# Rescheduling of the last two tiles on the tensor, scalar and vector engines of the two-stage gated attention and FFN kernel

A Trainium2 kernel in raw Bass, reviewed for correctness before it was run.

## The reference

~~~python
import numpy as np
import jax
import jax.numpy as jnp
def _softmax(x, axis=-1):
    return jax.nn.softmax(x, axis=axis)
def _gelu(x):
    return jax.nn.gelu(x, approximate=True)
def _silu(x):
    return jax.nn.silu(x)
def _sigmoid(x):
    return jax.nn.sigmoid(x)
def _layernorm(x, axis=-1, eps=1e-05):
    m = jnp.mean(x, axis=axis, keepdims=True)
    v = jnp.var(x, axis=axis, keepdims=True)
    return (x - m) / jnp.sqrt(v + eps)
def _scatter_add(tgt, idx, src, axis=0):
    return tgt.at[idx].add(src)
def _segment_sum(src, seg, n):
    return jax.ops.segment_sum(src, seg, n)
kernel_name = 'mk_flamingo_gated_d1_seqx_r2_99710b'
def setup_inputs(seed: int=0):
    np.random.seed(seed)
    _w = jnp.asarray
    def _rec_inputs():
        import jax
        import jax.numpy as jnp
        _rk = jax.random.key(seed)
        x = -0.000125 + 0.9999 * jax.random.normal(jax.random.fold_in(_rk, 1), (4, 2048, 512), jnp.float32)
        _lenS = 2048 - jax.random.randint(jax.random.fold_in(_rk, 7), (4,), 0, max(1, 2048 // 4) + 1, jnp.int32)
        _lenS2 = 77 - jax.random.randint(jax.random.fold_in(_rk, 8), (4,), 0, max(1, 77 // 4) + 1, jnp.int32)
        _ctx_1024P = jax.random.normal(jax.random.fold_in(_rk, 11), (4, 16, 512), jnp.float32)
        _ctx_1024c = jax.random.dirichlet(jax.random.fold_in(_rk, 511), 0.3 * jnp.ones((16,), jnp.float32), (4, 77))
        _ctx_1024t = jnp.einsum('bsk,bkd->bsd', _ctx_1024c, _ctx_1024P)
        _ctx_1024t = _ctx_1024t * jax.lax.rsqrt(jnp.mean(jnp.square(_ctx_1024t)) + 1e-12) * 0.953939
        ctx_1024 = 4.13588e-05 + 0.999923 * (_ctx_1024t + 0.3 * jax.random.normal(jax.random.fold_in(_rk, 611), (4, 77, 512), jnp.float32))
        _g = jax.random.normal(jax.random.fold_in(_rk, 9001), (2, 1), jnp.float32)
        _g = jnp.sign(_g) * jnp.maximum(jnp.abs(_g), 1.0) + (_g == 0) * 1.0
        g_xattn = _g[0]
        g_ffn = _g[1]
        return (x, ctx_1024, g_xattn, g_ffn)
    x, ctx_1024, g_xattn, g_ffn = _rec_inputs()
    def _L0_xattn_setup():
        import jax, jax.numpy as jnp
        import numpy as np
        key = jax.random.key(seed)
        k1, k2 = jax.random.split(key)
        hidden_states = jax.random.normal(k1, (8, 2048, 512), dtype=jnp.float32)
        visual_hidden_state = jax.random.normal(k2, (8, 512, 512), dtype=jnp.float32)
        return {'hidden_states': hidden_states, 'visual_hidden_state': visual_hidden_state}
    _L0_xattn_all = _L0_xattn_setup()
    _L0_xattn_in = {k: v for k, v in _L0_xattn_all.items() if k in ()}
    del _L0_xattn_all
    def _L0_ffn_setup():
        import jax, jax.numpy as jnp
        import numpy as np
        ALPHA = 1.0
        key = jax.random.key(seed)
        ks = jax.random.split(key, 7)
        B, S, IN, OUT = (8, 4096, 512, 512)
        RANK, DDIM, UDIM = (4, 100, 50)
        return {'hidden_states': jax.random.normal(ks[0], (B, S, IN), dtype=jnp.float32), 'W': jax.random.normal(ks[1], (OUT, IN), dtype=jnp.float32) * 0.02, 'b': jax.random.normal(ks[2], (OUT,), dtype=jnp.float32) * 0.02, 'lora_down': jax.random.normal(ks[3], (RANK, DDIM), dtype=jnp.float32) * 0.1, 'lora_up': jax.random.normal(ks[4], (UDIM, RANK), dtype=jnp.float32) * 0.1, 'down_aux': jax.random.normal(ks[5], (DDIM, IN), dtype=jnp.float32) * 0.03, 'up_aux': jax.random.normal(ks[6], (OUT, UDIM), dtype=jnp.float32) * 0.03}
    _L0_ffn_all = _L0_ffn_setup()
    _L0_ffn_in = {k: v for k, v in _L0_ffn_all.items() if k in ('W', 'b', 'lora_down', 'lora_up', 'down_aux', 'up_aux')}
    del _L0_ffn_all
    return {'x': x, 'ctx_1024': ctx_1024, 'g_xattn': g_xattn, 'g_ffn': g_ffn, 'L0_ffn_W': _L0_ffn_in['W'], 'L0_ffn_b': _L0_ffn_in['b'], 'L0_ffn_lora_down': _L0_ffn_in['lora_down'], 'L0_ffn_lora_up': _L0_ffn_in['lora_up'], 'L0_ffn_down_aux': _L0_ffn_in['down_aux'], 'L0_ffn_up_aux': _L0_ffn_in['up_aux']}
def reference(x, ctx_1024, g_xattn, g_ffn, L0_ffn_W, L0_ffn_b, L0_ffn_lora_down, L0_ffn_lora_up, L0_ffn_down_aux, L0_ffn_up_aux):
    import jax
    import jax.numpy as jnp
    def _L0_xattn_ref(hidden_states, visual_hidden_state):
        import jax, jax.numpy as jnp
        import numpy as np
        fusion_scores = jnp.einsum('bsd,bvd->bsv', hidden_states, visual_hidden_state)
        fusion_probs = jax.nn.softmax(fusion_scores, axis=-1)
        fusion_output = jnp.einsum('bsv,bvd->bsd', fusion_probs, visual_hidden_state)
        return fusion_output
    def _L0_ffn_ref(hidden_states, W, b, lora_down, lora_up, down_aux, up_aux):
        import jax, jax.numpy as jnp
        import numpy as np
        ALPHA = 1.0
        lilora_weight = up_aux @ (lora_up @ (lora_down @ down_aux))
        base = jnp.einsum('bsi,oi->bso', hidden_states, W) + b
        delta = jnp.einsum('bsi,oi->bso', hidden_states, lilora_weight)
        return base + ALPHA * delta
    x = x + jnp.tanh(g_xattn[0]) * _L0_xattn_ref(_layernorm(x, axis=-1), ctx_1024)
    x = x + jnp.tanh(g_ffn[0]) * _L0_ffn_ref(_layernorm(x, axis=-1), L0_ffn_W, L0_ffn_b, L0_ffn_lora_down, L0_ffn_lora_up, L0_ffn_down_aux, L0_ffn_up_aux)
    return x
_drawn_inputs = setup_inputs
def setup_inputs(seed=0):
    import zlib
    import numpy as np
    out = dict(_drawn_inputs(seed))
    spreads = {}
    factors = {'L0_ffn_b': 4.324,
     'L0_ffn_lora_down': 3.111,
     'L0_ffn_lora_up': 3.38,
     'L0_ffn_down_aux': 3.202,
     'L0_ffn_up_aux': 3.347}
    for name, (base, spread) in spreads.items():
        noise = np.random.default_rng([zlib.crc32(name.encode()), seed]).standard_normal(out[name].shape)
        drawn = base * np.exp(spread * noise) if base else spread * noise
        out[name] = jnp.asarray(drawn.astype(out[name].dtype))
    for name, factor in factors.items():
        out[name] = (out[name] * factor).astype(out[name].dtype)
    return out
~~~

## The kernel before

This version passed the check below.

~~~python
from contextlib import ExitStack
import concourse.bass as bass
from concourse import mybir
F32 = mybir.dt.float32
F32R = mybir.dt.float32r
ALU = mybir.AluOpType
ACT = mybir.ActivationFunctionType
AX = mybir.AxisListType
P = 128
EPS = 1e-5
XRING = 8
UNIT = 2
ORING = 4
TRING = 4
YRING = 3
def build_kernel(nc, x, xt_in, ctx_in, W, b_gates, low_in, low_out, out):
    B, S, D = x.shape
    V = ctx_in.shape[1]
    LR = low_in.shape[1] - D
    U = low_out.shape[0]
    LQ = 32
    KC = D // P
    TB = S // P
    T = B * TB
    HB = XRING
    STATS, ROWS, CENTRE, TURN, PRODUCT, TAKE, SWITCH = HB, HB + 1, HB + 2, HB + 3, HB + 4, HB + 5, 2 * HB - 1
    H = D // 2
    VP = V + 1
    Q = P // 2
    R = V - Q
    K0 = 96 + R
    DMAS = 5
    assert TB == 2 * HB and V + R <= 96 and D == 512
    x_units = x.rearrange("b (u p n) d -> (b u) p n d", p=P, n=UNIT)
    out_units = out.rearrange("b (u p n) d -> (b u) p n d", p=P, n=UNIT)
    with ExitStack() as stack:
        def sb(name, shape, dt=F32):
            return stack.enter_context(nc.sbuf_tensor(name, shape, dt))
        def ps(name, shape, dt=F32):
            return stack.enter_context(nc.psum_tensor(name, shape, dt))
        def sem(name):
            return stack.enter_context(nc.semaphore(name))
        ident = sb("ident", [P, P])
        b_row = sb("b_row", [P, D + 2])
        tg = sb("tg", [P, 2])
        half_neg = sb("half_neg", [P, 2])
        eps = sb("eps", [P, 2])
        bias_g = sb("bias_g", [P, D])
        low_in_sb = sb("low_in_sb", [low_in.shape[0], LR + D])
        low_out_sb = sb("low_out_sb", [U, LR + D])
        up_st = sb("up_st", [LR, D], F32R)
        dn_st = sb("dn_st", [LR, D], F32R)
        dn_bn = sb("dn_bn", [LR, 6])
        dn_mv = sb("dn_mv", [LR, 2])
        w_rows = sb("w_rows", [P, KC, D])
        w_cent = sb("w_cent", [P, KC, D])
        w_bn = sb("w_bn", [P, 2, 6])
        w_mv = sb("w_mv", [P, 2, 2])
        w_nmean = sb("w_nmean", [P, 2])
        wc = sb("wc", [P, KC, 2, D + VP], F32R)
        c_rows = sb("c_rows", [V, D])
        c_bn = sb("c_bn", [V, 6])
        c_mv = sb("c_mv", [V, 2])
        c_cent = sb("c_cent", [V, D])
        ct = sb("ct", [P, 2, KC, V], F32R)
        v_hi = sb("v_hi", [V, 2 * D], F32R)
        v_lo = sb("v_lo", [V, 2 * D], F32R)
        stacks = sb("stacks", [P, 2, 2, 2 * D], F32R)
        x_sb = sb("x_sb", [P, XRING, D])
        xt_raw = sb("xt_raw", [P, XRING // UNIT, UNIT, KC, P])
        xT = sb("xT", [P, TRING, 2, KC, P], F32R)
        bn = sb("bn", [P, 2, 6])
        stat = sb("stat", [P, 4, 3])
        stat_eps = sb("stat_eps", [P, 4, 2])
        rs = sb("rs", [P, 4, 2])
        s_max = sb("s_max", [P, 2])
        neg_max = sb("neg_max", [P, 2])
        expd = sb("expd", [P, 2, Q + V])
        e_sum = sb("e_sum", [P, 2])
        e_inv = sb("e_inv", [P, 2])
        p_ext = sb("p_ext", [P, 2, 2 * V])
        pT = sb("pT", [P, 2, 2, P], F32R)
        x1 = sb("x1", [P, 2, D])
        x1_sum = sb("x1_sum", [P, 2])
        x1_nmean = sb("x1_nmean", [P, 2])
        squares = sb("squares", [P, D])
        x1_bias = sb("x1_bias", [P, 4, D])
        o_sb = sb("o_sb", [P, ORING, D])
        y_ps = ps("y_ps", [P, YRING, 2, D])
        a_ps = ps("a_ps", [P, D])
        c_ps = ps("c_ps", [P, D])
        ct_ps = c_ps[:, 0:KC * V].rearrange("p (c v) -> p c v", c=KC)
        def y_half(k, h):
            return y_ps[:, k % YRING, h, :]
        def y_both(k):
            return y_ps[:, k % YRING, :, 0:H]
        def scores(k):
            return y_half(k, 1)[:, H:H + V]
        def p_transposed(k):
            return y_half(k, 0)[:, H:H + P]
        def twice(k):
            e = expd[:, k % 2, 0:1]
            return bass.AP(tensor=e.tensor, offset=e.offset, ap=[e.ap[0], [Q, 2], [1, V]])
        def cw_ps(n):
            return a_ps[0:V, :] if n == 0 else c_ps[0:V, :]
        def w_bank(c):
            return y_ps[:, 1 + c // 2, c % 2, :]
        ld_x = [sem(f"ld_x{i}") for i in range(XRING // UNIT)]
        st_o = [sem(f"st_o{i}") for i in range(ORING // UNIT)]
        ld_w = [sem(f"ld_w{i}") for i in range(2)]
        ld_b, ld_gates, ld_in, ld_out, ld_ctx = (sem(n) for n in ("ld_b", "ld_gates", "ld_in", "ld_out", "ld_ctx"))
        zeroed, ident_ok, tg_ok, biasg_ok = (sem(n) for n in ("zeroed", "ident_ok", "tg_ok", "biasg_ok"))
        low_mm, dn_own, dn_ok, up_hi_ok, up_ok = (sem(n) for n in ("low_mm", "dn_own", "dn_ok", "up_hi_ok", "up_ok"))
        w_centred = [sem(f"w_centred{i}") for i in range(2)]
        w_own, w_nmean_ok, w_tr, w_hi_ok, w_lo_ok = (sem(n) for n in ("w_own", "w_nmean_ok", "w_tr", "w_hi_ok", "w_lo_ok"))
        c_own, c_centred, c_tr, ct_hi_ok, ct_lo_ok = (sem(n) for n in ("c_own", "c_centred", "c_tr", "ct_hi_ok", "ct_lo_ok"))
        c_cols, cw_mm, v_hi_ok, v_lo_ok = (sem(n) for n in ("c_cols", "cw_mm", "v_hi_ok", "v_lo_ok"))
        stacked = [sem(f"stacked{i}") for i in range(2)]
        ld_xt = [sem(f"ld_xt{i}") for i in range(XRING // UNIT)]
        xh_ready, xl_ready, x_done = (sem(n) for n in ("xh_ready", "xl_ready", "x_done"))
        bn_ok, mv_ready, rs_own, rs_ready = (sem(n) for n in ("bn_ok", "mv_ready", "rs_own", "rs_ready"))
        max_own, nmax_ready, exp_done, inv_ready, p_ready = (
            sem(n) for n in ("max_own", "nmax_ready", "exp_done", "inv_ready", "p_ready"))
        expd_ok = sem("expd_ok")
        s_ready, pt_ready, pT_hi, pT_lo, a_ready, y_ready = (
            sem(n) for n in ("s_ready", "pt_ready", "pT_hi", "pT_lo", "a_ready", "y_ready"))
        last_x1b_ready = sem("last_x1b_ready")
        x1_ready, nmean_ready, var1_ready, x1b_ready, out_ready = (
            sem(n) for n in ("x1_ready", "nmean_ready", "var1_ready", "x1b_ready", "out_ready"))
        def all_tiles(step, prep):
            for t in range(T + 1):
                step(t, t)
                if t % TB >= HB and t < T - TB:
                    prep(t // TB + 1, t % TB)
        def switches(t, k):
            return t % TB == k and t < T - TB
        def real(t):
            return 0 <= t < T
        def first(t, n):
            return t < n
        def x_landed(eng, t, k):
            eng.wait_ge(ld_x[k % XRING // UNIT], 16 * (unit_turn(t, k, XRING) + 1))
        def xt_landed(eng, t, k):
            eng.wait_ge(ld_xt[k % XRING // UNIT], 16 * (unit_turn(t, k, XRING) + 1))
        def unit_turn(t, k, ring):
            return t // ring
        block = stack.enter_context(nc.Block())
        def load_w(eng, half):
            eng.dma_start(w_rows[:, 2 * half:2 * half + 2, :],
                          W.rearrange("(c p) d -> p c d", p=P)[:, 2 * half:2 * half + 2, :]).then_inc(ld_w[half], 16)
        @block.sync
        def _(sp):
            def load_x(u, slot):
                sp.dma_start(x_sb[:, UNIT * slot:UNIT * slot + UNIT, :],
                             x_units[u:u + 1].rearrange("o p n d -> p (o n) d")).then_inc(ld_x[slot], 16)
            def load_xt(u, slot):
                sp.dma_start(xt_raw[:, slot:slot + 1, :, :, :].rearrange("p o n c r -> p (o n c r)"),
                             xt_in[u:u + 1].rearrange("o p e -> p (o e)")).then_inc(ld_xt[slot], 16)
            def load_ctx(n):
                sp.dma_start(c_rows[:, :], ctx_in[n:n + 1].rearrange("o v d -> (o v) d")).then_inc(ld_ctx, 16)
            def stack_rows(n, part):
                if n == 0:
                    sp.wait_ge(zeroed, 1)
                else:
                    sp.wait_ge(y_ready, TB * n - (HB if part == 0 else 0))
                sp.wait_ge(v_hi_ok, 2 * n + 2)
                hi, lo, to = v_hi[:, :].bitcast(F32), v_lo[:, :].bitcast(F32), stacks[:, part, :, :].bitcast(F32)
                for rows, source in ((to[0:V, 0, :], hi), (to[96:K0, 0, :], hi[Q:V, :]), (to[0:Q, 1, :], hi[0:Q, :])):
                    sp.dma_start(rows, source).then_inc(stacked[part], 16)
                sp.wait_ge(v_lo_ok, 2 * n + 2)
                for rows, source in ((to[V:V + R, 0, :], lo[Q:V, :]), (to[Q:P, 1, :], lo[0:Q, :])):
                    sp.dma_start(rows, source).then_inc(stacked[part], 16)
            def unit(u):
                o, i, later = u % (ORING // UNIT), u % (XRING // UNIT), u + XRING // UNIT
                sp.wait_ge(out_ready, UNIT * u + UNIT)
                sp.dma_start(out_units[u].rearrange("p n d -> p (n d)"),
                             o_sb[:, UNIT * o:UNIT * o + UNIT, :].rearrange("p n d -> p (n d)")).then_inc(st_o[o], 16)
                if later < T // UNIT:
                    load_x(later, i)
                    sp.wait_ge(xl_ready, UNIT * u + UNIT)
                    load_xt(later, i)
            sp.dma_start(low_in_sb[:, :], low_in).then_inc(ld_in, 16)
            sp.dma_start(low_out_sb[:, :], low_out).then_inc(ld_out, 16)
            load_w(sp, 1)
            load_xt(0, 0)
            load_x(0, 0)
            for u in range(1, XRING // UNIT):
                load_xt(u, u)
                load_x(u, u)
            for part in range(2):
                stack_rows(0, part)
            NU = TB // UNIT
            for u in range(B * NU - 1):
                n, k = u // NU, u % NU
                if n < B - 1:
                    if k == 1:
                        sp.wait_ge(v_lo_ok, 2 * n + 2)
                        load_ctx(n + 1)
                    if k >= NU - 2:
                        stack_rows(n + 1, k - (NU - 2))
                unit(u)
            for n in range(UNIT):
                t = T - UNIT + n
                sp.wait_ge(out_ready, t + 1)
                sp.dma_start(out_units[T // UNIT - 1][:, n, :], o_sb[:, t % ORING, :]).then_inc(st_o[-1], 16)
            for i, s in enumerate(st_o):
                sp.wait_ge(s, 16 * (T // ORING) + (16 * (UNIT - 1) if i == len(st_o) - 1 else 0))
        @block.gpsimd
        def _(pool):
            pool.memset(ident[:, :], 0.0).then_inc(ident_ok, 1)
            pool.memset(half_neg[:, :], -0.5).then_inc(ident_ok, 1)
            pool.memset(eps[:, :], EPS).then_inc(ident_ok, 1)
            pool.wait_ge(ident_ok, 3)
            pool.affine_select(out=ident[:, :], in_=ident[:, :], compare_op=ALU.not_equal, fill=1.0,
                               base=0, pattern=[[-1, P]], channel_multiplier=1).then_inc(ident_ok, 1)
            pool.memset(stacks[:, :, 0, :].bitcast(F32), 0.0).then_inc(zeroed, 1)
            pool.memset(wc[:, :, :, D + V:D + VP].bitcast(F32), 0.0).then_inc(zeroed, 1)
            def x_lo(t, k):
                pool.wait_ge(xh_ready, t + 1)
                pool.tensor_tensor(xT[:, k % TRING, 1, :, :], xt_raw[:, k % XRING // UNIT, k % UNIT, :, :],
                                   xT[:, k % TRING, 0, :, :].bitcast(F32), ALU.subtract).then_inc(xl_ready, 1)
            def step(t, k):
                if real(t - 1) and real(t):
                    j, q = (k - 1) % 2, (k - 1) % 4
                    if first(t - 1, 1):
                        pool.wait_ge(biasg_ok, 1)
                    pool.wait_ge(x1_ready, t)
                    if not first(t, 5):
                        pool.wait_ge(out_ready, t - 4)
                    pool.tensor_tensor(x1_bias[:, q, :], x1[:, j, :], bias_g[:, :], ALU.add).then_inc(x1b_ready, 1)
                if not real(t):
                    if real(t + 2):
                        x_lo(t + 2, k + 2)
                q, a, b = (k + 2) % 4, 0 if real(t + 2) else 1, 2 if real(t - 1) else 1
                if real(t - 1):
                    pool.wait_ge(var1_ready, t)
                if real(t + 2):
                    pool.wait_ge(mv_ready, t + 3)
                pool.tensor_tensor(stat_eps[:, q, a:b], stat[:, q, 1 + a:1 + b], eps[:, a:b], ALU.add).then_inc(rs_own, 1)
                pool.wait_ge(rs_own, t + 3)
                pool.tensor_tensor(rs[:, q, a:b], stat_eps[:, q, a:b], half_neg[:, a:b], ALU.pow).then_inc(rs_ready, 1)
                if real(t) and real(t + 2):
                    x_lo(t + 2, k + 2)
            def prep(n, k):
                pass
            for k in (-2, -1):
                step(k, k)
            all_tiles(step, prep)
        @block.scalar
        def _(act):
            load_w(act, 0)
            act.dma_start(c_rows[:, :], ctx_in[0]).then_inc(ld_ctx, 16)
            act.dma_start(b_row[:, D:D + 2], b_gates[D:D + 2].partition_broadcast(P)).then_inc(ld_gates, 16)
            act.dma_start(b_row[:, 0:D], b_gates[0:D].partition_broadcast(P)).then_inc(ld_b, 16)
            def ctx_rows_hi(n):
                act.wait_ge(ld_ctx, 16 * n + 16)
                if n == 0:
                    act.wait_ge(tg_ok, 1)
                else:
                    for s in stacked:
                        act.wait_ge(s, 16 * DMAS * n)
                act.activation(v_hi[:, 0:D], c_rows[:, :], ACT.Copy, scale=tg[0:V, 0:1]).then_inc(v_hi_ok, 1)
            def ctx_product_hi(n):
                act.wait_ge(cw_mm, n + 1)
                act.activation(v_hi[:, D:2 * D], cw_ps(n), ACT.Copy, scale=tg[0:V, 0:1]).then_inc(v_hi_ok, 1)
            def prep(n, k):
                if k == TURN:
                    act.wait_ge(c_tr, n + 1)
                    act.activation(ct[:, 0, :, :], ct_ps, ACT.Copy).then_inc(ct_hi_ok, 1)
            def ctx_columns(n):
                if n == 0:
                    act.wait_ge(zeroed, 2)
                else:
                    act.wait_ge(s_ready, TB * n)
                act.wait_ge(ct_lo_ok, n + 1)
                for part in range(2):
                    act.activation(wc[:, :, part, D:D + V], ct[:, part, :, :].bitcast(F32), ACT.Copy).then_inc(c_cols, 1)
            def x_hi(t, k):
                xt_landed(act, t, k)
                if not first(t, TRING):
                    act.wait_ge(x_done, t - TRING + 1)
                act.activation(xT[:, k % TRING, 0, :, :], xt_raw[:, k % XRING // UNIT, k % UNIT, :, :], ACT.Copy)\
                    .then_inc(xh_ready, 1)
            def p_hi(t, k):
                act.wait_ge(pt_ready, t + 1)
                act.activation(pT[0:96, k % 2, 0, :], p_transposed(k)[0:96, :], ACT.Copy).then_inc(pT_hi, 1)
                act.activation(pT[Q:P, k % 2, 1, :], p_transposed(k)[0:Q, :], ACT.Copy).then_inc(pT_hi, 1)
            def exponents(t, k):
                j = k % 2
                act.wait_ge(nmax_ready, t + 1)
                if first(t, 1):
                    act.wait_ge(expd_ok, 1)
                act.activation(expd[:, j, 0:V], scores(k), ACT.Exp, bias=neg_max[:, j:j + 1],
                               scale=rs[:, k % 4, 0:1], accum_out=e_sum[:, j:j + 1]).then_inc(exp_done, 1)
            def probabilities(t, k):
                j = k % 2
                act.wait_ge(inv_ready, t + 1)
                act.activation(p_ext[:, j, :].rearrange("p (a v) -> p a v", a=2), twice(k), ACT.Copy,
                               scale=e_inv[:, j:j + 1]).then_inc(p_ready, 1)
            def variance(t, k):
                s = (k + 3) % 4
                act.wait_ge(nmean_ready, t + 1)
                act.activation(squares[:, :], x1[:, k % 2, :], ACT.Square, bias=x1_nmean[:, k % 2:k % 2 + 1],
                               scale=D ** -0.5, accum_out=stat[:, s, 2:3]).then_inc(var1_ready, 1)
            def step(t, k):
                if real(t - 1):
                    p_hi(t - 1, k - 1)
                if switches(t, SWITCH):
                    ctx_columns(t // TB + 1)
                if real(t):
                    exponents(t, k)
                if real(t + 2):
                    x_hi(t + 2, k + 2)
                if real(t):
                    probabilities(t, k)
                if real(t - 1):
                    variance(t - 1, k - 1)
                if switches(t, STATS):
                    ctx_rows_hi(t // TB + 1)
                if switches(t, TAKE):
                    ctx_product_hi(t // TB + 1)
            act.wait_ge(ld_gates, 16)
            act.activation(tg[:, :], b_row[:, D:D + 2], ACT.Tanh).then_inc(tg_ok, 1)
            act.wait_ge(ld_w[1], 16)
            for i in range(2):
                act.activation(w_cent[:, 2 + i, :], w_rows[:, 2 + i, :], ACT.Copy, scale=-1.0 / D,
                               accum_out=w_nmean[:, i:i + 1]).then_inc(w_nmean_ok, 1)
            act.wait_ge(low_mm, 2)
            act.activation(up_st[:, :], c_ps[0:LR, :], ACT.Copy).then_inc(up_hi_ok, 1)
            for i in range(2):
                act.wait_ge(w_nmean_ok, i + 1)
                act.activation(w_cent[:, 2 + i, :], w_rows[:, 2 + i, :], ACT.Identity, bias=w_nmean[:, i:i + 1])\
                    .then_inc(w_centred[1], 1)
            for k in (0, 1):
                x_hi(k, k)
            act.wait_ge(tg_ok, 1)
            for c in range(KC):
                act.wait_ge(w_tr, c + 1)
                act.activation(wc[:, c, 0, 0:D], w_bank(c), ACT.Copy, scale=tg[:, 1:2]).then_inc(w_hi_ok, 1)
                if c == 0:
                    prep(0, TURN)
            ctx_rows_hi(0)
            ctx_columns(0)
            ctx_product_hi(0)
            act.wait_ge(ld_b, 16)
            act.activation(bias_g[:, :], b_row[:, 0:D], ACT.Copy, scale=tg[:, 1:2]).then_inc(biasg_ok, 1)
            all_tiles(step, prep)
        @block.tensor
        def _(pe):
            pe.wait_ge(ld_in, 16)
            pe.matmul(a_ps[0:LR, :], low_in_sb[:, 0:LR], low_in_sb[:, LR:LR + D], start=True, stop=True)\
                .then_inc(low_mm, 1)
            pe.wait_ge(ld_out, 16)
            pe.matmul(c_ps[0:LR, :], low_out_sb[:, 0:LR], low_out_sb[:, LR:LR + D], start=True, stop=True)\
                .then_inc(low_mm, 1)
            def prep(n, k):
                if k == TURN:
                    pe.wait_ge(c_centred, n + 1)
                    if n == 0:
                        pe.wait_ge(up_ok, 1)
                    else:
                        pe.wait_ge(v_lo_ok, 2 * n)
                    for c in range(KC):
                        mm = pe.transpose(ct_ps[:, c, :], c_cent[:, c * P:(c + 1) * P], ident[0:V, 0:V])
                    mm.then_inc(c_tr, 1)
                if k == PRODUCT:
                    pe.wait_ge(ct_hi_ok, n + 1)
                    if n:
                        pe.wait_ge(ct_lo_ok, n + 1)
                    m = 0
                    for c in range(KC):
                        for lhs, rhs in ((0, 0), (0, 1), (1, 0)):
                            if n == 0 and lhs == 1 and c == 0:
                                pe.wait_ge(ct_lo_ok, 1)
                            if n == 0 and lhs == 0:
                                pe.wait_ge(w_lo_ok if rhs else w_hi_ok, c + 1)
                            mm = pe.matmul(cw_ps(n), ct[:, lhs, c, :], wc[:, c, rhs, 0:D],
                                           start=(m == 0), stop=(m == 3 * KC - 1))
                            m += 1
                    mm.then_inc(cw_mm, 1)
            def x_product(t, k, h, chunks):
                n = H if h == 0 else H + VP
                for c in chunks:
                    for part, w in ((0, 0), (0, 1), (1, 0)):
                        mm = pe.matmul(y_half(k, h)[:, 0:n], xT[:, k % TRING, part, c, :], wc[:, c, w, h * H:h * H + n],
                                       start=(c == 0 and part == 0 and w == 0),
                                       stop=(c == KC - 1 and part == 1), skip_group_check=True)
                if chunks[-1] == KC - 1:
                    mm.then_inc(s_ready if h == 1 else x_done, 1)
            def p_transpose(t, k):
                pe.wait_ge(p_ready, t + 1)
                pe.matmul(p_transposed(k)[0:96, :], p_ext[:, k % 2, 0:96], ident[:, :],
                          is_transpose=True, start=False, stop=True, skip_group_check=True).then_inc(pt_ready, 1)
            def p_product(t, k):
                pe.wait_ge(pT_hi, 2 * t + 2)
                pe.wait_ge(pT_lo, 2 * t + 2)
                pair = k % TB // HB
                if k % HB == 0:
                    pe.wait_ge(stacked[pair], 16 * DMAS * (t // TB + 1))
                if not first(t, 1):
                    pe.wait_ge(x1_ready, t)
                rows = (K0, P)
                for s in range(2):
                    mm = pe.matmul(a_ps[:, :], pT[0:rows[s], k % 2, s, :], stacks[0:rows[s], pair, s, 0:D],
                                   start=(s == 0), stop=(s == 1))
                mm.then_inc(a_ready, 1)
                for h in (1, 0):
                    for s in range(2):
                        mm = pe.matmul(y_half(k, h)[:, 0:H], pT[0:rows[s], k % 2, s, :],
                                       stacks[0:rows[s], pair, s, D + h * H:D + (h + 1) * H],
                                       start=False, stop=(s == 1), skip_group_check=True)
                mm.then_inc(y_ready, 1)
            def step(t, k):
                if real(t):
                    pe.wait_ge(xl_ready, t + 1)
                    if not first(t, YRING):
                        pe.wait_ge(out_ready, t - YRING + 1)
                    if k % TB == 0:
                        pe.wait_ge(c_cols, 2 * (t // TB) + 2)
                    x_product(t, k, 1, range(0, 1))
                if real(t - 1):
                    p_transpose(t - 1, k - 1)
                if real(t):
                    x_product(t, k, 1, range(1, KC))
                    x_product(t, k, 0, range(0, KC // 2))
                if real(t - 1):
                    p_product(t - 1, k - 1)
                if real(t):
                    x_product(t, k, 0, range(KC // 2, KC))
            def w_transposes(half):
                for i in range(2):
                    pe.wait_ge(w_centred[half], i + 1)
                    o = 2 * half + i
                    for c in range(KC):
                        pe.matmul(w_bank(c)[:, o * P:(o + 1) * P], w_cent[:, o, c * P:(c + 1) * P], ident[:, :],
                                  is_transpose=True, start=(o == 0), stop=False, skip_group_check=True)
            pe.wait_ge(ident_ok, 4)
            w_transposes(0)
            w_transposes(1)
            pe.wait_ge(dn_ok, 1)
            pe.wait_ge(up_ok, 1)
            for c in range(KC):
                pe.matmul(w_bank(c), dn_st[:, c * P:(c + 1) * P], up_st[:, :], start=False, stop=True,
                          skip_group_check=True).then_inc(w_tr, 1)
            prep(0, TURN)
            prep(0, PRODUCT)
            all_tiles(step, prep)
        @block.vector
        def _(dve):
            dve.memset(expd[:, :, :], 0.0).then_inc(expd_ok, 1)
            def ctx_rows_lo(n):
                dve.wait_ge(c_own, 2 * n + 1)
                dve.wait_ge(v_hi_ok, 2 * n + 1)
                dve.scalar_tensor_tensor(out=v_lo[:, 0:D], in0=c_rows[:, :], scalar=tg[0:V, 0:1],
                                         in1=v_hi[:, 0:D].bitcast(F32), op0=ALU.mult, op1=ALU.subtract)\
                    .then_inc(v_lo_ok, 1)
            def ctx_mean(n):
                dve.bn_aggr(c_mv[:, :], c_bn[:, :]).then_inc(c_own, 1)
            def prep(n, k):
                if k == STATS:
                    dve.wait_ge(ld_ctx, 16 * n + 16)
                    dve.bn_stats(c_bn[:, :], c_rows[:, :]).then_inc(c_own, 1)
                if k == ROWS:
                    ctx_rows_lo(n)
                    ctx_mean(n)
                if k == CENTRE:
                    dve.wait_ge(c_own, 2 * n + 2)
                    dve.tensor_scalar(c_cent[:, :], c_rows[:, :], c_mv[:, 0:1], None, ALU.subtract)\
                        .then_inc(c_centred, 1)
                if k == TURN:
                    dve.wait_ge(ct_hi_ok, n + 1)
                    dve.tensor_tensor(ct[:, 1, :, :], ct_ps, ct[:, 0, :, :].bitcast(F32), ALU.subtract)\
                        .then_inc(ct_lo_ok, 1)
                if k == TAKE:
                    dve.wait_ge(v_hi_ok, 2 * n + 2)
                    dve.scalar_tensor_tensor(out=v_lo[:, D:2 * D], in0=cw_ps(n), scalar=tg[0:V, 0:1],
                                             in1=v_hi[:, D:2 * D].bitcast(F32), op0=ALU.mult, op1=ALU.subtract)\
                        .then_inc(v_lo_ok, 1)
            def row_stats(t, k):
                x_landed(dve, t, k)
                dve.bn_stats(bn[:, k % 2, :], x_sb[:, k % XRING, :]).then_inc(bn_ok, 1)
                dve.wait_ge(bn_ok, t + 1)
                dve.bn_aggr(stat[:, k % 4, 0:2], bn[:, k % 2, :]).then_inc(mv_ready, 1)
            def maxima(t, k):
                j = k % 2
                dve.wait_ge(s_ready, t + 1)
                dve.reduce_max(s_max[:, j:j + 1], scores(k), AX.X).then_inc(max_own, 1)
                dve.wait_ge(max_own, t + 1)
                dve.wait_ge(rs_ready, t + 1)
                dve.tensor_scalar(neg_max[:, j:j + 1], s_max[:, j:j + 1], rs[:, k % 4, 0:1], -1.0,
                                  ALU.mult, ALU.mult).then_inc(nmax_ready, 1)
            def x1_rows(t, k):
                j = k % 2
                dve.wait_ge(a_ready, t + 1)
                if not first(t, 2):
                    dve.wait_ge(var1_ready, t - 1)
                    dve.wait_ge(x1b_ready, t - 1)
                dve.scalar_tensor_tensor(out=x1[:, j, :], in0=a_ps[:, :], scalar=1.0, in1=x_sb[:, k % XRING, :],
                                         op0=ALU.mult, op1=ALU.add, accum_out=x1_sum[:, j:j + 1])\
                    .then_inc(x1_ready, 1)
            def x1_mean(t, k):
                j = k % 2
                dve.wait_ge(x1_ready, t + 1)
                dve.tensor_scalar(x1_nmean[:, j:j + 1], x1_sum[:, j:j + 1], -D ** -1.5, None, ALU.mult)\
                    .then_inc(nmean_ready, 1)
            def inverse(t, k):
                j = k % 2
                dve.wait_ge(exp_done, t + 1)
                dve.reciprocal(e_inv[:, j:j + 1], e_sum[:, j:j + 1]).then_inc(inv_ready, 1)
            def p_lo(t, k):
                j, r = k % 2, p_transposed(k)
                dve.wait_ge(pT_hi, 2 * t + 1)
                dve.tensor_tensor(pT[96:K0, j, 0, :], r[Q:V, :], pT[Q:V, j, 0, :].bitcast(F32), ALU.subtract)\
                    .then_inc(pT_lo, 1)
                dve.wait_ge(pT_hi, 2 * t + 2)
                dve.tensor_tensor(pT[0:Q, j, 1, :], r[0:Q, :], pT[0:Q, j, 0, :].bitcast(F32), ALU.subtract)\
                    .then_inc(pT_lo, 1)
            def output(t, k):
                q = k % 4
                dve.wait_ge(y_ready, t + 1)
                dve.wait_ge(rs_ready, t + 4)
                if t == T - 1:
                    dve.wait_ge(last_x1b_ready, 1)
                else:
                    dve.wait_ge(x1b_ready, t + 1)
                if not first(t, ORING):
                    dve.wait_ge(st_o[q // UNIT], 16 * unit_turn(t, k, ORING))
                dve.scalar_tensor_tensor(out=o_sb[:, q, :].rearrange("p (h d) -> p h d", h=2), in0=y_both(k),
                                         scalar=rs[:, (k + 3) % 4, 1:2],
                                         in1=x1_bias[:, q, :].rearrange("p (h d) -> p h d", h=2),
                                         op0=ALU.mult, op1=ALU.add).then_inc(out_ready, 1)
            def step(t, k):
                if real(t):
                    maxima(t, k)
                if real(t - 2):
                    output(t - 2, k - 2)
                if real(t):
                    inverse(t, k)
                if real(t - 1):
                    x1_rows(t - 1, k - 1)
                    x1_mean(t - 1, k - 1)
                if real(t + 2):
                    row_stats(t + 2, k + 2)
                if not real(t):
                    dve.tensor_tensor(x1_bias[:, (k - 1) % 4, :], x1[:, (k - 1) % 2, :], bias_g[:, :], ALU.add)\
                        .then_inc(last_x1b_ready, 1)
                if real(t):
                    p_lo(t, k)
                else:
                    output(t - 1, k - 1)
            dve.wait_ge(ld_w[0], 16)
            for c in range(2):
                dve.bn_stats(w_bn[:, c, :], w_rows[:, c, :]).then_inc(w_own, 1)
            for c in range(2):
                dve.wait_ge(w_own, c + 1)
                dve.bn_aggr(w_mv[:, c, :], w_bn[:, c, :]).then_inc(w_own, 1)
            for c in range(2):
                dve.wait_ge(w_own, 2 + c + 1)
                dve.tensor_scalar(w_cent[:, c, :], w_rows[:, c, :], w_mv[:, c, 0:1], None, ALU.subtract)\
                    .then_inc(w_centred[0], 1)
            dve.wait_ge(low_mm, 1)
            dve.bn_stats(dn_bn[:, :], a_ps[0:LR, :]).then_inc(dn_own, 1)
            dve.wait_ge(dn_own, 1)
            dve.bn_aggr(dn_mv[:, :], dn_bn[:, :]).then_inc(dn_own, 1)
            dve.wait_ge(dn_own, 2)
            dve.tensor_scalar(dn_st[:, :], a_ps[0:LR, :], dn_mv[:, 0:1], None, ALU.subtract).then_inc(dn_own, 1)
            dve.wait_ge(dn_own, 3)
            dve.scalar_tensor_tensor(out=dn_st[2 * LQ:LR, :], in0=a_ps[2 * LQ:LR, :], scalar=dn_mv[2 * LQ:LR, 0:1],
                                     in1=dn_st[2 * LQ:LR, :].bitcast(F32), op0=ALU.subtract, op1=ALU.subtract)\
                .then_inc(dn_ok, 1)
            dve.wait_ge(up_hi_ok, 1)
            dve.tensor_tensor(up_st[LQ:2 * LQ, :], c_ps[LQ:2 * LQ, :], up_st[LQ:2 * LQ, :].bitcast(F32),
                              ALU.subtract).then_inc(up_ok, 1)
            prep(0, STATS)
            dve.wait_ge(c_own, 1)
            ctx_mean(0)
            prep(0, CENTRE)
            dve.wait_ge(tg_ok, 1)
            for c in range(KC):
                dve.wait_ge(w_hi_ok, c + 1)
                dve.scalar_tensor_tensor(out=wc[:, c, 1, 0:D], in0=w_bank(c), scalar=tg[:, 1:2],
                                         in1=wc[:, c, 0, 0:D].bitcast(F32), op0=ALU.mult, op1=ALU.subtract)\
                    .then_inc(w_lo_ok, 1)
                if c == 0:
                    prep(0, TURN)
            ctx_rows_lo(0)
            row_stats(0, 0)
            prep(0, TAKE)
            row_stats(1, 1)
            all_tiles(step, prep)
def kernel(x, ctx_1024, g_xattn, g_ffn, L0_ffn_W, L0_ffn_b, L0_ffn_lora_down, L0_ffn_lora_up,
           L0_ffn_down_aux, L0_ffn_up_aux):
    import numpy as np
    import concourse.bacc as bacc
    from concourse.bass_utils import run_bass_kernel_spmd
    nc = bacc.Bacc("TRN2", target_bir_lowering=False, num_devices=1)
    def thrice(a):
        wide = np.zeros((a.shape[0], 64 + a.shape[1]), a.dtype)
        for q in range(3):
            wide[:, 32 * q:32 * q + a.shape[1]] = a
        return wide
    b, n, d = x.shape
    xt = np.reshape(x, (b * n // (UNIT * 128), 128, UNIT, d // 128, 128))
    xt = np.reshape(np.transpose(xt, (0, 4, 2, 3, 1)), (b * n // (UNIT * 128), 128, UNIT * d))
    ins = {
        "x": x, "xt": xt, "ctx": ctx_1024, "w": L0_ffn_W,
        "b_gates": np.concatenate([L0_ffn_b, g_xattn, g_ffn]),
        "low_in": np.concatenate([thrice(np.transpose(L0_ffn_lora_down)), L0_ffn_down_aux], axis=1),
        "low_out": np.concatenate([thrice(L0_ffn_lora_up), np.transpose(L0_ffn_up_aux)], axis=1),
    }
    arrays, args = {}, []
    for name, a in ins.items():
        arrays[f"in_{name}"] = np.ascontiguousarray(a)
        args.append(nc.dram_tensor(f"in_{name}", arrays[f"in_{name}"].shape, mybir.dt.from_np(arrays[f"in_{name}"].dtype),
                                   kind="ExternalInput").ap())
    out = nc.dram_tensor("out", x.shape, F32, kind="ExternalOutput").ap()
    build_kernel(nc, *args, out)
    r = run_bass_kernel_spmd(nc, [arrays], core_ids=[0])
    return r.results[0]["out"]
~~~

## The change

The change shortens the tail of the pipeline, where no further tile exists to fill the tensor engine's waits. Half of the second-to-last tile's h=0 product is held back, and most of the last tile's h=0 product is moved past its own transpose, so the tensor engine has work while the scalar and vector engines build `pT`. On the scalar and vector engines `variance(T-2)`, `output(T-3)` and `output(T-2)` move behind steps of the last tile, so that the critical chain runs first. The arithmetic and the order of each accumulation are meant to stay the same.

~~~diff
--- before.py
+++ after.py
@@ -126,10 +126,10 @@
             sem(n) for n in ("s_ready", "pt_ready", "pT_hi", "pT_lo", "a_ready", "y_ready"))
         last_x1b_ready = sem("last_x1b_ready")
         x1_ready, nmean_ready, var1_ready, x1b_ready, out_ready = (
             sem(n) for n in ("x1_ready", "nmean_ready", "var1_ready", "x1b_ready", "out_ready"))
-        def all_tiles(step, prep):
-            for t in range(T + 1):
+        def all_tiles(step, prep, until=T + 1):
+            for t in range(until):
                 step(t, t)
                 if t % TB >= HB and t < T - TB:
                     prep(t // TB + 1, t % TB)
         def switches(t, k):
@@ -304,17 +304,19 @@
                                scale=D ** -0.5, accum_out=stat[:, s, 2:3]).then_inc(var1_ready, 1)
             def step(t, k):
                 if real(t - 1):
                     p_hi(t - 1, k - 1)
+                if t == T:
+                    variance(t - 2, k - 2)
                 if switches(t, SWITCH):
                     ctx_columns(t // TB + 1)
                 if real(t):
                     exponents(t, k)
                 if real(t + 2):
                     x_hi(t + 2, k + 2)
                 if real(t):
                     probabilities(t, k)
-                if real(t - 1):
+                if real(t - 1) and t != T - 1:
                     variance(t - 1, k - 1)
                 if switches(t, STATS):
                     ctx_rows_hi(t // TB + 1)
                 if switches(t, TAKE):
@@ -424,10 +426,23 @@
                     x_product(t, k, 1, range(1, KC))
                     x_product(t, k, 0, range(0, KC // 2))
                 if real(t - 1):
                     p_product(t - 1, k - 1)
-                if real(t):
+                if real(t) and t != T - 2:
                     x_product(t, k, 0, range(KC // 2, KC))
+            def last_two():
+                a, b = T - 2, T - 1
+                pe.wait_ge(xl_ready, b + 1)
+                pe.wait_ge(out_ready, b - YRING + 1)
+                x_product(b, b, 1, range(0, KC // 2))
+                p_transpose(a, a)
+                x_product(b, b, 1, range(KC // 2, KC))
+                x_product(a, a, 0, range(KC // 2, KC))
+                p_product(a, a)
+                x_product(b, b, 0, range(0, 1))
+                p_transpose(b, b)
+                x_product(b, b, 0, range(1, KC))
+                p_product(b, b)
             def w_transposes(half):
                 for i in range(2):
                     pe.wait_ge(w_centred[half], i + 1)
                     o = 2 * half + i
@@ -443,9 +458,10 @@
                 pe.matmul(w_bank(c), dn_st[:, c * P:(c + 1) * P], up_st[:, :], start=False, stop=True,
                           skip_group_check=True).then_inc(w_tr, 1)
             prep(0, TURN)
             prep(0, PRODUCT)
-            all_tiles(step, prep)
+            all_tiles(step, prep, T - 1)
+            last_two()
         @block.vector
         def _(dve):
             dve.memset(expd[:, :, :], 0.0).then_inc(expd_ok, 1)
             def ctx_rows_lo(n):
@@ -531,9 +547,9 @@
                                          op0=ALU.mult, op1=ALU.add).then_inc(out_ready, 1)
             def step(t, k):
                 if real(t):
                     maxima(t, k)
-                if real(t - 2):
+                if real(t - 2) and t < T - 1:
                     output(t - 2, k - 2)
                 if real(t):
                     inverse(t, k)
                 if real(t - 1):
@@ -545,9 +561,11 @@
                     dve.tensor_tensor(x1_bias[:, (k - 1) % 4, :], x1[:, (k - 1) % 2, :], bias_g[:, :], ALU.add)\
                         .then_inc(last_x1b_ready, 1)
                 if real(t):
                     p_lo(t, k)
-                else:
+                if t >= T - 1:
+                    output(t - 2, k - 2)
+                if t == T:
                     output(t - 1, k - 1)
             dve.wait_ge(ld_w[0], 16)
             for c in range(2):
                 dve.bn_stats(w_bn[:, c, :], w_rows[:, c, :]).then_inc(w_own, 1)
~~~

## The check

The check is the build for the chip, then a run in the instruction-level simulator with its race detector on. The run must end, and the outputs must be finite and agree with the reference within bounds. The ways it can end:

A. it passes
B. a data race: two accesses to the same memory (SBUF, PSUM or DRAM) that nothing orders, a PSUM bank conflict among them
C. a semaphore race: a wait that different increments can meet, or an increment or clear that is not ordered with a wait and can change what the wait sees
D. deadlock or hang: instructions wait on each other for ever, whether the build finds the cycle, the simulator stops, or the run times out
E. NaN or inf turns up in an output or on the way
F. wrong values: finite, but they differ from the reference by more than the check allows
G. a read of memory that was never written or still holds another tile's data, or an access out of bounds
H. the build refuses the kernel: no space, an operand or instruction that the hardware rules do not allow, or a check of the builder such as low-precision accumulation
I. the chip stops the program with an error

## The review, before the run

Constants: T=64, TB=16, YRING=3, ORING=TRING=4, KC=4, H=256, so a=62 and b=63.

**PSUM banks, the main risk.** `p_transposed(k)` is `y_half(k, 0)[:, H:H + P]`. It lies in the same 2 KiB bank as the h=0 product, which occupies columns 0:256 of `y_half(k, 0)`.

In the old order, all of `x_product(t-1, 0)` was issued before `p_transpose(t-1)`. The next PE write to that bank was in `p_product(t-1)`, behind `pe.wait_ge(pT_hi, 2 * t + 2)` and the matching `pT_lo` wait. PE therefore never wrote the bank while ACT (`p_hi`) or DVE (`p_lo`) read it.

`last_two` breaks this twice.
- After `p_transpose(a, a)`, `x_product(a, a, 0, range(KC // 2, KC))` writes bank `y_half(62, 0)` on all 128 partitions. `p_hi(62)` and `p_lo(62)` read columns 256:384 of that bank after `pt_ready` reaches 63. Only six matmuls lie between, with no wait.
- After `p_transpose(b, b)`, `x_product(b, b, 0, range(1, KC))` issues nine matmuls at once into `y_half(63, 0)`. ACT enters `p_hi(63)` as soon as `pt_ready` reaches 64, because `variance(62)` was moved behind it. At N=256 the nine take about 1 µs, so the overlap is certain in time as well as unordered.

The columns are disjoint, but the bank and quadrants are the same. The Trainium skill's PSUM page says a TensorE write against a ScalarE or VectorE access to one bank × quadrant is a collision even at disjoint columns.

The old code respects this rule. In `p_lo`, the second wait, `dve.wait_ge(pT_hi, 2 * t + 2)`, has no data reason. It only keeps DVE's read of `r[0:Q]` away from ACT's second read of the same partitions. The first `p_lo` read uses partitions 64:77 while ACT may be on 0:64, which are other quadrants.

**`squares`.** `variance(62)` and `variance(63)` now run back to back in ACT step 64. Formerly DVE's `output(62)`, through `rs_ready` and `var1_ready`, preceded `x1_rows(63)` and so ordered the two writes. Now only ACT program order does. This is a smaller doubt, since it is the same engine and a scratch destination.

**Written bits.** `x_product(63, 0)` chunk 0 carries `start=True` and precedes `p_transpose(63)`. Tile 62's start is in step 62. Both transposes find clear bits and overwrite, and later chunks use `start=False`. Values are safe.

**Deadlock.**
- PE waits for `out_ready` 61. `output(60)` still runs in DVE step 62, because 62 < T-1.
- `p_product(62)` needs `pT_lo` 126 from DVE step 62 and `x1_ready` 62. Both are available.
- `output(61)` needs `rs_ready` 65, from Pool step 62 after `var1_ready` 62. `variance(61)` stays in ACT step 62.
- `output(62)` needs `rs_ready` 66, so `var1_ready` 63. `variance(62)` follows `p_hi(63)`, which needs only PE and the already issued `probabilities(63)`.
- `x1_rows(63)` needs `var1_ready` 62 and `x1b_ready` 62. Both are met.

No cycle appears.

**Counts.** `s_ready` and `x_done` each still reach 64 in tile order. `out_ready` is raised for 61, 62, 63 in order, so the stores are right. `until=T - 1` stops PE's loop after t=62, and no context prep is lost because `t < T - TB` guards it.

**Reuse.** Delayed `output(61)` reads ring slot 1, which PE no longer writes. `xT` slot 2, `x1[0]`, `stat[:, 1, 2]` and `rs[:, 0, 1]` have no later writer that reaches them early.

**Shapes, dtypes, numerics.** Operands are unchanged; only the issue order of the same instructions moves.

Least trusted place: `x_product(b, b, 0, range(1, KC))` directly behind `p_transpose(b, b)`, with its twin for tile a next.

A 19%, B 74%, C 1%, D 1%, E 1%, F 1%, G 1%, H 1%, I 1%.

Forecast: B.

## The result

The version failed with a data race.

~~~text
PsumBankConflict: PSUM bank conflict (core 0): Activation READ(y_ps) and the earlier PE WRITE(y_ps) both use PSUM bank 4, partitions 0-31, and nothing orders them: the earlier instruction is PE instruction #2045 and engine Activation is only synchronized with PE instructions through #2033. Two engines may not access one 2048-byte PSUM bank within the same 32-partition quadrant at the same time, reads included and whether or not their bytes overlap (here partitions 0-127 on PE and 0-95 on Activation): the bank is one single-ported RAM per partition and the hardware does not arbitrate. On trn2 the NEFF runs to completion and NRT reports TRAINIUM_NC_ERROR_TYPE_PSUM_COLLISION (NRT_EXEC_COMPLETED_WITH_ERR, code 1004), a colliding read can return corrupted data and a colliding Activation or DVE write is mostly dropped; measured for every pairing of a PE write, an Activation read or write and a DVE read or write in one block, clean across quadrants and across banks. Order the two with a semaphore wait, or put them on different banks. (neuron-cc's scheduler fences such pairs, in a pass concourse does not run; Tile serializes the accesses to each PSUM bank.)
Prior Instruction I-4243 :  PE Matmult out=[dt.float32@y_ps_set+2048:[[3072, 128], [1, 256]]] in=[dt.float32r@wc_set+3540:[[4720, 128], [1, 256]], dt.float32r@xT_set+2944:[[4096, 128], [1, 128]]] start_tensor_calc=False stop_tensor_calc=True tile_size=(128, 128) tile_position=(0, 0)  update:S[x_done]++1
Current Instruction I-1766 : ACT Activation wait:S[pt_ready]>=63 out=[dt.float32r@pT_set:[[512, 96], [1, 128]]] in=[dt.float32@y_ps_set+2304:[[3072, 96], [1, 128]], 0, 1, 0] func=ActivationFunctionType.Copy  update:S[pT_hi]++1
~~~

## The repair

A later version passed the same check. Against the failing version:

~~~diff
--- before.py
+++ after.py
@@ -83,7 +83,7 @@
         x1 = sb("x1", [P, 2, D])
         x1_sum = sb("x1_sum", [P, 2])
         x1_nmean = sb("x1_nmean", [P, 2])
-        squares = sb("squares", [P, D])
+        squares = sb("squares", [P, 2, D])
         x1_bias = sb("x1_bias", [P, 4, D])
         o_sb = sb("o_sb", [P, ORING, D])
         y_ps = ps("y_ps", [P, YRING, 2, D])
@@ -97,6 +97,8 @@
         def scores(k):
             return y_half(k, 1)[:, H:H + V]
         def p_transposed(k):
+            if k >= T - 2:
+                return c_ps[:, (k - T + 2) * P:(k - T + 3) * P]
             return y_half(k, 0)[:, H:H + P]
         def twice(k):
             e = expd[:, k % 2, 0:1]
@@ -300,7 +302,7 @@
             def variance(t, k):
                 s = (k + 3) % 4
                 act.wait_ge(nmean_ready, t + 1)
-                act.activation(squares[:, :], x1[:, k % 2, :], ACT.Square, bias=x1_nmean[:, k % 2:k % 2 + 1],
+                act.activation(squares[:, k % 2, :], x1[:, k % 2, :], ACT.Square, bias=x1_nmean[:, k % 2:k % 2 + 1],
                                scale=D ** -0.5, accum_out=stat[:, s, 2:3]).then_inc(var1_ready, 1)
             def step(t, k):
                 if real(t - 1):
@@ -392,7 +394,7 @@
             def p_transpose(t, k):
                 pe.wait_ge(p_ready, t + 1)
                 pe.matmul(p_transposed(k)[0:96, :], p_ext[:, k % 2, 0:96], ident[:, :],
-                          is_transpose=True, start=False, stop=True, skip_group_check=True).then_inc(pt_ready, 1)
+                          is_transpose=True, start=(t >= T - 2), stop=True, skip_group_check=True).then_inc(pt_ready, 1)
             def p_product(t, k):
                 pe.wait_ge(pT_hi, 2 * t + 2)
                 pe.wait_ge(pT_lo, 2 * t + 2)
~~~

## Which parts matter

Each of these was run through the same check:

- only the part of the repair at lines 86 to 86 (from `squares = sb("squares", [P, D])`) of the failing version: was refused by the build ("AssertionError: activation free size mismatch: AP[0] has 1024 elements per partition, AP[1] has 512 elements per partition /   line 349, in _: all_tiles(step, prep) /   line 132, in all_tiles: step(t, t)")
- only the part of the repair at lines 100 to 100 (from `return y_half(k, 0)[:, H:H + P]`) of the failing version: failed with a data race ("RaceCondition: Single-core race (core 0) / WRITE(squares) without proper synchronization with prior op WRITE(squares) which is Activation instruction #418, but this WRITE is only synchronized with Activation instructions through #417. / Prior Instruction I-1776 : ACT Activation wait:S[nmean_ready]>=63 out=[dt.float32@squares_set:[[512, 128], [1, 512]], dt.float32@stat_set+5:[[12, 128], [1, 1]]] in=[dt.float32@x1_set:[[1024, 128], [1, 512]], dt.float32@x1_nmean_set:[[2, 128], [1, 1]], 0.04419417382415922, 0] func=ActivationFunctionType.Square  update:S[va")
- only the part of the repair at lines 303 to 303 (from `act.activation(squares[:, :], x1[:, k % 2, :], ACT.Square, bias=x1_nme`) of the failing version: was refused by the build ("IndexError: too many indices for AP: access pattern is 2-dimensional, but 3 were indexed /   line 349, in _: all_tiles(step, prep) /   line 132, in all_tiles: step(t, t)")
- the repair without its part at lines 86 to 86 (from `squares = sb("squares", [P, D])`) of the failing version: was refused by the build ("IndexError: too many indices for AP: access pattern is 2-dimensional, but 3 were indexed /   line 351, in _: all_tiles(step, prep) /   line 134, in all_tiles: step(t, t)")
- the repair without its part at lines 303 to 303 (from `act.activation(squares[:, :], x1[:, k % 2, :], ACT.Square, bias=x1_nme`) of the failing version: was refused by the build ("AssertionError: activation free size mismatch: AP[0] has 1024 elements per partition, AP[1] has 512 elements per partition /   line 351, in _: all_tiles(step, prep) /   line 134, in all_tiles: step(t, t)")
- the repair without its part at lines 395 to 395 (from `is_transpose=True, start=False, stop=True, skip_group_check=True).then`) of the failing version: gave wrong values ("output 0 (4, 2048, 512): relative error 3.823e+00 (under 2e-2 is asked for); farthest at (3, 1936, 49): 612.1001586914062 for 0.33761608600616455")

## Why

**The bank.** `p_transposed(k)` was `y_half(k, 0)[:, H:H + P]`, in the same PSUM bank as tile k's h=0 product (columns 0:256). Before the change, every h=0 chunk of a tile was issued before its transpose. The next PE write to that bank came in `p_product`, behind the waits on `pT_hi` and `pT_lo`, so PE stayed out of the bank while ACT and DVE read it.

`last_two` puts h=0 chunks after the transpose, with no wait in front of them:

~~~python
p_transpose(a, a)
x_product(b, b, 1, range(KC // 2, KC))
x_product(a, a, 0, range(KC // 2, KC))
~~~

**The report, counted out.** T is 64, so a is 62.
- The matmul writes at `y_ps_set+2048`. At 512 floats a bank, that is bank 4: 62 % 3 = 2, h = 0.
- Its `xT` offset 2944 is 2·1024 + 512 + 3·128: ring slot 2, part 1, chunk 3. It also increments `x_done`, so it is the last matmul of `x_product(a, a, 0, ...)`.
- The ACT copy reads at offset 2304, column 256 of that bank, after `pt_ready` reaches 63. That is `p_hi(62)`.
- After the transpose come six matmuls for tile 63 and six for tile 62. 2033 + 12 = 2045, so #2033 is the transpose.

ACT is synchronized through the transpose and no further. Tile 63 repeats the pattern with nine matmuls into `y_half(63, 0)`. The failing run does not report that pair; the code gives it.

**A second race.** With only the `p_transposed` part applied, the check fails on two unordered writes of `squares`. The prior write waits for `nmean_ready` 63, so it is `variance(62)`, which the change placed directly before `variance(63)`.
- Formerly DVE ran `output(62)` before `x1_rows(63)`. Its `rs_ready` wait of 66 implied `var1_ready` 63.
- Now `output(62)` runs after `x1_rows(63)`, whose wait on `var1_ready` asks only for 62.
- `variance(63)` is still ordered, through `p_product(63)`, behind `p_hi(63)`, whose second copy ACT issues just before `variance(62)`. That fits "through #417" against #418.

**The repair.**
- `p_transposed` sends the last two tiles to `c_ps[:, 0:128]` and `c_ps[:, 128:256]`. The late h=0 chunks then share no bank with the readers. This is a cure. Tile 63's transpose comes after `p_product(62)`, whose waits end tile 62's reads of `c_ps`.
- `start=(t >= T - 2)` is needed only because of that move. `c_ps` last held a context product, whose matmuls left written bits set. Without this line the outputs are wrong (relative error 3.823e+00). The farthest point, row 1936 of batch 3, is unit 7, p = 72, n = 0, hence tile 3·16 + 14 = 62. In the old bank the product's own `start=True` had cleared the bits, and `start=False` was right.
- `squares` with two slots and the index `k % 2` remove the second race: `variance(62)` and `variance(63)` write different halves. Slot reuse two tiles later is ordered by `x1_rows` waiting for `var1_ready` t - 1. The two lines go together: either one without the other is refused by the build.

**Not settled.** No run has the two `squares` lines without the `p_transposed` line. No run shows tile 63's bank conflict by itself. A repair with waits instead of a new bank is also not run.

## On a chip

The bank conflict would do harm if the accesses overlap in time: the Trainium skill's PSUM page and the tool message say the run ends with code 1004 and a colliding read can return corrupted data, but how often they overlap was not measured here. The `squares` race looks harmless to the result, because no line of the code reads `squares`; nothing shown tests that on a chip.

## The review in hindsight

The forecast and the cause were right. The deciding step was to compare the address of `p_transposed(k)` with that of the h=0 product, then look for a wait between `p_transpose(a, a)` and the chunks after it. Its "six matmuls lie between" matches the tool's numbers, 2033 + 6 + 6 = 2045.

The review ranked tile 63 first, while the report names tile 62; by the code both pairs are unordered, so that is no error. Two flaws remain.

The review called the overlap at tile 63 "certain in time", although nothing shown gives the rate of these float32r matmuls. The missing order was enough.

It also set `squares` aside as "a smaller doubt, since it is the same engine and a scratch destination". It had already worked out that only ACT program order was left between the two writes. The run with only the `p_transposed` line shows that the check rejects exactly that, so this was a second fault of the same letter.

## What to carry to other kernels

When matmuls are moved past a transpose or another PSUM result that ACT or DVE reads, compare banks and quadrants, not columns: a later PE write to the same bank and quadrant must be ordered with that read by a wait even where the bytes are disjoint. When an operation is delayed, list every order that its waits gave to others, including write after write to a scratch tile on one engine. When a PSUM result moves to another bank, decide its start flag again from the written bits that bank's last matmuls left, and check for a group still open there, whose bits a start flag would clear.
